# A change to a kernel

A Trainium2 kernel in raw Bass. Each change is traced through the code before it is run; then its result is given, and at the end why.

## The inputs

From the reference program:

~~~python
kernel_name = 'mk_gnn_ffn_d1_gnn_r8_3840d2'
~~~

The reference program's inputs, by name, type and shape:

~~~text
x: float32 [1250, 512]
src: int32 [41250]
dst: int32 [41250]
edge_weight: float32 [41250]
L0_gnn_w1: float32 [512, 512]
L0_gnn_w2: float32 [512, 512]
L0_gnn_w3: float32 [512, 512]
L0_gnn_b1: float32 [512]
L0_gnn_b2: float32 [512]
L0_gnn_b3: float32 [512]
L0_ffn_Wg: float32 [512, 8]
L0_ffn_bg: float32 [8]
L0_ffn_W1: float32 [8, 512, 256]
L0_ffn_b1: float32 [8, 256]
L0_ffn_W2: float32 [8, 256, 512]
L0_ffn_b2: float32 [8, 512]
~~~

## The kernel

This version passes the check below. Parts that the changes do not touch are left out, as marked.

~~~python
from contextlib import ExitStack
import numpy as np
import concourse.bass as bass
from concourse import mybir
ALU = mybir.AluOpType
ACT = mybir.ActivationFunctionType
F32 = mybir.dt.float32
I32 = mybir.dt.int32
U32 = mybir.dt.uint32
DVE = mybir.EngineType.DVE
PE = mybir.EngineType.PE
P = 128
GROUP = 3
WINDOW = 16
EPS = 1e-5
TOP_K = 2
CAP_TILES = 3
def split_shapes(n_nodes, n_edges):
    tiles = -(-n_nodes // P)
    tiles += tiles % 2
    pairs = tiles // 2
    groups = -(-n_edges // (P * GROUP))
    per_pair = -(-groups // pairs)
    per_pair += per_pair % 2
    return tiles, pairs, per_pair, per_pair * pairs
def gnn_moe_layer(nc, x, src, dst, first_dst, edge_w, w_gnn, b_gnn, wg, bg, w1, b1, w2, b2, out, y_rows, routes, n_nodes):
    D = x.shape[1]
    KD = D // P
    E, _, F = w1.shape
    KF = F // P
    T = x.shape[0] // P
    PAIRS = T // 2
    TOK = T * P
    NB = T
    GROUPS = first_dst.shape[1]
    EDGE_TILES = GROUPS * GROUP
    PER_PAIR = GROUPS // PAIRS
    COLS = NB * WINDOW
    WINDOWS = TOK // WINDOW
    ROUTES = E * T
    CAP = CAP_TILES * P
    assert D == 512 and COLS <= 512 and T % 2 == 0 and T >= 6 and PER_PAIR % 2 == 0 and E <= 8
    ctx = ExitStack()
    with ctx:
        def sb(name, shape, dt=F32):
            return ctx.enter_context(nc.sbuf_tensor(name, shape, dt))
        def ps(name, shape):
            return ctx.enter_context(nc.psum_tensor(name, shape, F32))
        def sem(name):
            return ctx.enter_context(nc.semaphore(name))
        ident = sb("ident", [P, P])
        iota = sb("iota", [P, COLS])
        ones = sb("ones", [P, P])
        ones_col = ones[:, 0:1]
        before = sb("before", [P, P])
        real = sb("real", [P, 1])
        unreal_row = sb("unreal_row", [P, TOP_K])
        token_i = sb("token_i", [P, T], I32)
        xs = sb("xs", [P, T, D])
        gate = sb("gate", [P, T, D])
        support = sb("support", [P, T, D])
        adj = sb("adj", [P, NB, TOK + WINDOW])
        adj_block = sb("adj_block", [P, TOK])
        adjT = sb("adjT", [P, 2, NB, P])
        wproj = sb("wproj", [P, 3 * KD * D])
        w_gnn_sb = wproj[:, :].rearrange("p (m k n) -> p m k n", m=3, k=KD)
        b2_sb = wproj[:, 0:E * D].rearrange("p (e d) -> p e d", e=E)
        b_gnn_sb = sb("b_gnn_sb", [P, 3, D])
        xn = sb("xn", [P, 2, D])
        xT = sb("xT", [P, 2, KD, P])
        pair = sb("pair", [P, 2, D])
        trans, keep = pair[:, 0, :], pair[:, 1, :]
        x1 = pair
        mv2 = sb("mv2", [P, 2, 2])
        std2 = sb("std2", [P, 2])
        norm2 = sb("norm2", [P, 2, 2])
        stats = sb("stats", [P, T, 6])
        mv = sb("mv", [P, T, 2])
        std = sb("std", [P, T])
        norm = sb("norm", [P, T, 2])
        src_i = sb("src_i", [P, EDGE_TILES], I32)
        dst_i = sb("dst_i", [P, EDGE_TILES], I32)
        base_i = sb("base_i", [P, GROUPS], I32)
        edge_w_sb = sb("edge_w_sb", [P, EDGE_TILES])
        src_lo = src_i[:, :].bitcast(F32)
        dst_f = dst_i[:, :].bitcast(F32)
        block_i = sb("block_i", [P, EDGE_TILES], I32)
        block_col = block_i[:, :].bitcast(F32)
        outside = sb("outside", [P, EDGE_TILES])
        below = sb("below", [P, EDGE_TILES])
        col = sb("col", [P, EDGE_TILES])
        strays = sb("strays", [P, 1])
        strays_i = sb("strays_i", [1, 1], I32)
        now = sb("now", [P, 3, PER_PAIR * GROUP])
        rows = sb("rows", [P, 2, GROUP, P])
        cols = sb("cols", [P, 2, GROUP, COLS])
        wg_sb = sb("wg_sb", [P, KD, E])
        bg_sb = sb("bg_sb", [P, E])
        b1_sb = sb("b1_sb", [P, KF, E])
        w1_sb = sb("w1_sb", [P, 2, KD, F])
        w2_sb = sb("w2_sb", [P, 2, KF, D])
        logits = sb("logits", [P, 2, E])
        best = sb("best", [P, 2, 8])
        best_i = sb("best_i", [P, 2, 8], U32)
        best_f = sb("best_f", [P, 2, TOP_K])
        odds = sb("odds", [P, 2])
        odds1 = sb("odds1", [P, 2])
        hit = sb("hit", [P, 2, TOP_K, E])
# ... lines 109 to 129 left out
        def carve(*shape):
            nonlocal taken
            size = int(np.prod(shape))
            a = room[:, taken:taken + size]
            taken += size
            return a
        y_in = carve(2, CAP_TILES, D).rearrange("p (u c d) -> p u c d", u=2, c=CAP_TILES)
        y_inT = carve(KD, CAP).rearrange("p (k n) -> p k n", k=KD)
        hT = carve(KF, CAP).rearrange("p (f n) -> p f n", f=KF)
        y_out = carve(2, CAP_TILES, D).rearrange("p (u c d) -> p u c d", u=2, c=CAP_TILES)
        bank = [ps(f"bank{i}", [P, 512]) for i in range(8)]
        turn_bank = bank[0:2]
        proj_bank = bank[2:5]
        edge_bank = bank[5:7]
        misc_bank = bank[7]
        agg_bank = bank[2:4]
        adj_bank = bank[4:7]
        in_bank = [bank[0], bank[1], bank[7]]
        up_bank = bank[2:4]
        down_bank = bank[4:7]
        s_x = sem("s_x")
        s_edges = sem("s_edges")
        s_wproj = sem("s_wproj")
        s_small = sem("s_small")
        s_expert = [sem("s_expert_even"), sem("s_expert_odd")]
        s_zero = sem("s_zero")
        s_const = sem("s_const")
        s_adj_zero = sem("s_adj_zero")
# ... lines 158 to 161 left out
        s_xn = sem("s_xn")
        s_turn = sem("s_turn")
        s_xT = sem("s_xT")
        s_proj = sem("s_proj")
        s_bank_free = [sem(f"s_bank{m}_free") for m in range(3)]
        s_support = sem("s_support")
        s_trans = sem("s_trans")
        s_trans_free = sem("s_trans_free")
        s_gate_in = sem("s_gate_in")
        s_gate = sem("s_gate")
        s_mix = sem("s_mix")
        s_onehot = sem("s_onehot")
        s_group = sem("s_group")
        s_flush = sem("s_flush")
        s_strays = sem("s_strays")
        s_count = sem("s_count")
        s_branch = sem("s_branch")
        s_redo = sem("s_redo")
        s_redo_onehot = sem("s_redo_onehot")
        s_redo_group = sem("s_redo_group")
        s_redo_flush = sem("s_redo_flush")
        s_now = sem("s_now")
        s_redo_copy = sem("s_redo_copy")
        s_rec2 = sem("s_rec2")
        s_adj_block = sem("s_adj_block")
# ... lines 187 to 244 left out
        def tile(a, t):
            return a[:, bass.ds(t, 1), :].rearrange("p a d -> p (a d)")
        def one(a, t, j):
            return a[:, bass.ds(t, 1), j]
        def settle(eng):
            eng.sem_inc(s_settled, 1)
        MORE = T - CAP_TILES
        def beyond_share(eng, kind, body):
            eng.wait_ge(s_over, 1)
            over = nc.values_load(over_i[0:1, 0:1], engines=[kind], min_val=0, max_val=1)
            with eng.If(over == 0):
                eng.nop()
            with eng.Else():
                body()
        @block.sync
        def _(sp):
            sp.dma_start(dst_i[:, :], dst).then_inc(s_edges, 16)
            sp.dma_start(base_i[:, :], first_dst.broadcast_to([P, GROUPS])).then_inc(s_edges, 16)
            sp.dma_start(src_i[:, :], src).then_inc(s_edges, 16)
            sp.dma_start(edge_w_sb[:, :], edge_w).then_inc(s_edges, 16)
            sp.dma_start(xs[:, :, :], x.rearrange("(t p) d -> p t d", p=P)).then_inc(s_x, 16)
            for m in range(3):
                sp.dma_start(w_gnn_sb[:, m, :, :], w_gnn[m].rearrange("(k p) n -> p k n", p=P)).then_inc(s_wproj, 16)
            for m in range(3):
                sp.dma_start(b_gnn_sb[:, m, :], b_gnn[m:m + 1, :].broadcast_to([P, D])).then_inc(s_small, 16)
            sp.dma_start(wg_sb[:, :, :], wg.rearrange("(k p) e -> p k e", p=P)).then_inc(s_small, 16)
            sp.dma_start(bg_sb[:, :], bg.broadcast_to([P, E])).then_inc(s_small, 16)
            sp.dma_start(b1_sb[:, :, :], b1).then_inc(s_small, 16)
            def load_expert(e, u):
                sp.dma_start(w1_sb[:, u, :, :],
                             w1[bass.ds(e, 1)].rearrange("a (k p) f -> p (a k) f", p=P)).then_inc(s_expert[u], 16)
                sp.dma_start(w2_sb[:, u, :, :],
                             w2[bass.ds(e, 1)].rearrange("a (k p) n -> p (a k) n", p=P)).then_inc(s_expert[u], 16)
# ... lines 278 to 286 left out
            sp.wait_ge(s_proj, 3 * T)
            sp.dma_start(b2_sb, b2.broadcast_to([P, E * D])).then_inc(s_b2, 16)
            with sp.Fori(0, PAIRS) as i:
                for u in range(2):
# ... lines 291 to 304 left out
            def load_more():
                sp.wait_ge(s_down, E * CAP_TILES)
                with sp.Fori(0, E) as e:
                    sp.wait_ge(s_more_down, e * MORE + 1)
                    sp.dma_start(w1_sb[:, 0, :, :],
                                 w1[bass.ds(e, 1)].rearrange("a (k p) f -> p (a k) f", p=P)).then_inc(s_more_expert, 16)
                    sp.dma_start(w2_sb[:, 0, :, :],
                                 w2[bass.ds(e, 1)].rearrange("a (k p) n -> p (a k) n", p=P)).then_inc(s_more_expert, 16)
# ... lines 313 to 316 left out
        def _(pool):
            pool.memset(ident[:, :], 0.0).then_inc(s_zero, 1)
            pool.iota(iota[:, :], [[1, COLS]], base=0, channel_multiplier=0,
                      allow_small_or_imprecise_dtypes=True).then_inc(s_const, 1)
            pool.memset(ones[:, :], 1.0).then_inc(s_const, 1)
            pool.wait_ge(s_zero, 1)
# ... lines 323 to 334 left out
            pool.wait_ge(s_zero, 2 + CAP_TILES)
            pool.iota(token_i[:, :], [[P, T]], base=0, channel_multiplier=1).then_inc(s_ahead, 1)
            nodes = n_nodes - (T - 1) * P
            pool.memset(real[:, :], 1.0).then_inc(s_zero, 1)
            pool.iota(unreal_row[:, :], [[1, TOP_K]], base=P * ROUTES, channel_multiplier=TOP_K,
                      allow_small_or_imprecise_dtypes=True).then_inc(s_zero, 1)
            pool.wait_ge(s_const, 3)
            pool.affine_select(out=before[:, :], in_=ones[:, :], compare_op=ALU.is_gt, fill=0.0,
# ... lines 343 to 348 left out
            with pool.Fori(0, PAIRS) as i:
                for u in range(2):
# ... lines 351 to 353 left out
                    pool.wait_ge(s_gate, t + 1)
                    pool.tensor_tensor(keep, trans, gt, ALU.mult).then_inc(s_mix, 1)
                    pool.wait_ge(s_mix, t * 2 + 1)
                    pool.tensor_tensor(keep, trans, keep, ALU.subtract).then_inc(s_mix, 1)
                    pool.wait_ge(s_mix, t * 2 + 2)
                    pool.tensor_tensor(xt, xt, keep, ALU.add).then_inc(s_trans_free, 1)
            def add_y(t, u):
                pool.wait_ge(s_y, t + 1)
                pool.tensor_tensor(tile(xs, t), x1[:, u, :], xn[:, u, :], ALU.add).then_inc(s_x1y, 1)
            def save_routes(t, u):
                pool.wait_ge(s_routed, t + 1)
                settle(pool)
                for j in range(TOP_K):
                    pool.indirect_dma_start(routes[:, :], bass.IndirectOffsetOnAxis(ap=row_i[:, u, j, :], axis=0),
                                            route[:, u, j, :], None).then_inc(s_route_saved[u], 16)
            add_y(0, 0)
            add_y(1, 1)
# ... lines 371 to 377 left out
            def get(e, i, u):
                pool.tensor_copy(get_token[:, u, :], table[:, bass.ds(e * T, CAP_TILES), 0]).then_inc(s_get_token, 1)
                pool.wait_ge(s_get_token, e + 1)
                settle(pool)
                for c in range(CAP_TILES):
                    pool.indirect_dma_start(y_in[:, u, c, :], None, y_rows[:, :],
                                            bass.IndirectOffsetOnAxis(ap=get_token[:, u, c:c + 1], axis=0)
                                            ).then_inc(s_got[u], 16)
            def put(e, i, u, first=False):
                pool.tensor_copy(put_token[:, u, :], table[:, bass.ds(e * T, CAP_TILES), 0]).then_inc(s_put_token, 1)
                pool.wait_ge(s_put_token, e + 1)
                pool.wait_ge(s_scaled, e * CAP_TILES + CAP_TILES)
                if not first:
                    pool.wait_ge(s_added[1 - u], (i + u) * (16 * CAP_TILES))
                pool.sem_inc(s_y_out_free, 1)
                for c in range(CAP_TILES):
                    pool.indirect_dma_start(out[:, :], bass.IndirectOffsetOnAxis(ap=put_token[:, u, c:c + 1], axis=0),
                                            y_out[:, u, c, :], None, compute_op=ALU.add).then_inc(s_added[u], 16)
            for u in range(2):
                pool.wait_ge(s_y_saved[u], 16 * PAIRS)
            pool.wait_ge(s_table, 16)
            get(0, 0, 0)
            get(1, 0, 1)
            pool.wait_ge(s_out, 16 * T)
            def put_and_get(i, u, first):
                e = i * 2 + u
                put(e, i, u, first)
                pool.wait_ge(s_in_turned, e * CAP_TILES + CAP_TILES)
                get(e + 2, i + 1, u)
            put_and_get(0, 0, True)
            put_and_get(0, 1, False)
            with pool.Fori(1, E // 2 - 1) as i:
                put_and_get(i, 0, False)
                put_and_get(i, 1, False)
            put(E - 2, E // 2 - 1, 0)
            put(E - 1, E // 2 - 1, 1)
            def move_more():
                for u in range(2):
                    pool.wait_ge(s_added[u], 16 * CAP_TILES * (E // 2))
                pool.wait_ge(s_in_turned, E * CAP_TILES)
                with pool.Fori(0, E) as e:
                    with pool.Fori(0, MORE) as c:
# ... lines 420 to 429 left out
                        pool.indirect_dma_start(out[:, :],
                                                bass.IndirectOffsetOnAxis(ap=get_token[:, 0, 0:1], axis=0),
                                                y_out[:, 0, 0, :], None, compute_op=ALU.add).then_inc(s_more_added, 16)
                        pool.wait_ge(s_more_added, n * 16 + 16)
            beyond_share(pool, mybir.EngineType.Pool, move_more)
        @block.scalar
        def _(act):
            act.sem_inc(s_bank_free[0], 1)
            def normalize(t, u):
                act.activation(xn[:, u, :], tile(xs, t), ACT.Identity,
                               bias=one(norm, t, 1), scale=one(norm, t, 0)).then_inc(s_xn, 1)
            def turned(u, done):
                act.activation(xT[:, u, :, :], turn_bank[u][:, :].rearrange("p (k n) -> p k n", k=KD),
                               ACT.Copy).then_inc(done, 1)
            act.wait_ge(s_var, 1)
            act.activation(std[:, :], mv[:, :, 1], ACT.Sqrt).then_inc(s_std, 1)
            act.wait_ge(s_norm, 1)
            act.preload_act_table(ACT.Sigmoid)
            normalize(0, 0)
            normalize(1, 1)
            act.wait_ge(s_turn, 1)
            turned(0, s_xT)
            def project_pair(i, last):
                for u in range(2):
                    t = i * 2 + u
                    act.wait_ge(s_proj, t * 3 + 1)
                    settle(act)
                    act.activation(tile(support, t), proj_bank[0][:, :], ACT.Copy).then_inc(s_support, 1)
                    act.wait_ge(s_support, t + 1)
                    act.sem_inc(s_bank_free[0], 1)
                    if not (last and u):
                        act.wait_ge(s_turn, t + 2)
                        turned(1 - u, s_xT)
                    act.wait_ge(s_gate_in, t + 1)
                    settle(act)
                    act.activation(tile(gate, t), tile(gate, t), ACT.Sigmoid).then_inc(s_gate, 1)
                    if not last:
                        normalize(t + 2, u)
            with act.Fori(0, PAIRS - 1) as i:
                project_pair(i, False)
            project_pair(PAIRS - 1, True)
            act.preload_act_table(ACT.Sqrt)
            def turned_adj(t, u):
                act.wait_ge(s_adj_turn, t + 1)
                for c in range(3):
                    n = min(4, NB - 4 * c)
                    ins = act.activation(adjT[:, u, 4 * c:4 * c + n, :],
                                         adj_bank[c][:, 0:n * P].rearrange("p (k n) -> p k n", n=P), ACT.Copy)
                ins.then_inc(s_adjT, 1)
            def normalize_y(i, u, more, route):
                t = i * 2 + u
# ... lines 481 to 486 left out
                act.activation(xn[:, u, :], x1[:, u, :], ACT.Identity,
                               bias=norm2[:, u, 1:2], scale=norm2[:, u, 0:1]).then_inc(s_y, 1)
                if route:
                    exp_gap(t - 1, 1 - u)
# ... lines 491 to 495 left out
            def exp_gap(t, u):
                act.wait_ge(s_gap, t + 1)
                act.activation(odds[:, u:u + 1], odds[:, u:u + 1], ACT.Exp).then_inc(s_odds, 1)
# ... lines 499 to 510 left out
            act.preload_act_table(ACT.Gelu)
            def turned_in(c, done):
                act.activation(y_inT[:, :, c * P:(c + 1) * P],
                               in_bank[c][:, :].rearrange("p (k n) -> p k n", k=KD), ACT.Copy).then_inc(done, 1)
            def gelu(e, n, done):
                for f in range(KF):
                    ins = act.activation(hT[:, f, 0:n], up_bank[f][:, 0:n], ACT.Gelu,
                                         bias=b1_sb[:, f, bass.ds(e, 1)])
                ins.then_inc(done, 1)
            with act.Fori(0, E) as e:
                for c in range(CAP_TILES):
# ... lines 522 to 526 left out
            def gelu_more():
                with act.Fori(0, E) as e:
                    with act.Fori(0, MORE) as c:
                        n = e * MORE + c
                        act.wait_ge(s_more_turned, n + 1)
                        turned_in(0, s_more_inT)
                        act.wait_ge(s_more_up, n + 1)
                        settle(act)
                        gelu(e, P, s_more_h)
            beyond_share(act, mybir.EngineType.Activation, gelu_more)
        @block.tensor
        def _(pe):
            def turn(u, done):
                for k in range(KD):
                    ins = pe.transpose(turn_bank[u][:, k * P:(k + 1) * P], xn[:, u, k * P:(k + 1) * P], ident[:, :])
                ins.then_inc(done, 1)
            def edge_products(bank, slot, done):
                for j in range(GROUP):
                    ins = pe.matmul(bank[:, 0:COLS], rows[:, slot, j, :], cols[:, slot, j, :],
                                    start=(j == 0), stop=(j == GROUP - 1))
                ins.then_inc(done, 1)
            pe.wait_ge(s_const, 3)
            pe.wait_ge(s_xn, 1)
            turn(0, s_turn)
            pe.wait_ge(s_wproj, 16 * 3)
            def project_pair(i, last):
                g = 0
                for u in range(2):
                    t = i * 2 + u
                    for m in range(3):
                        for k in range(KD):
                            if g < PER_PAIR:
                                pe.wait_ge(s_onehot, i * PER_PAIR + g + 1)
                                edge_products(edge_bank[g % 2], g % 2, s_group)
                                g += 1
                            if k == 0:
                                if m == 0:
                                    pe.wait_ge(s_xT, t + 1)
                                pe.wait_ge(s_bank_free[m], t + 1)
                            ins = pe.matmul(proj_bank[m][:, :], xT[:, u, k, :], w_gnn_sb[:, m, k, :],
                                            start=(k == 0), stop=(k == KD - 1))
                        ins.then_inc(s_proj, 1)
                        if m == 1 and not (last and u):
                            pe.wait_ge(s_xn, t + 2)
                            turn(1 - u, s_turn)
            with pe.Fori(0, PAIRS - 1) as i:
                project_pair(i, False)
            project_pair(PAIRS - 1, True)
            pe.wait_ge(s_strays, 1)
            pe.matmul(misc_bank[0:1, 0:1], strays[:, :], ones_col[:, :], start=True, stop=True).then_inc(s_count, 1)
            pe.wait_ge(s_branch, 1)
            found = nc.values_load(strays_i[0:1, 0:1], engines=[PE], min_val=0, max_val=1)
            with pe.If(found == 0):
                pe.nop()
            with pe.Else():
                with pe.Fori(0, WINDOWS) as w:
                    with pe.Fori(0, GROUPS) as g:
                        pe.wait_ge(s_redo_onehot, w * GROUPS + g + 1)
                        edge_products(edge_bank[0], 0, s_redo_group)
            def turn_adj(t):
                pe.wait_ge(s_adj_block, t + 1)
                for k in range(NB):
                    ins = pe.transpose(adj_bank[k // 4][:, (k % 4) * P:(k % 4 + 1) * P],
                                       adj_block[:, k * P:(k + 1) * P], ident[:, :])
                ins.then_inc(s_adj_turn, 1)
            def aggregate(t, u):
                pe.wait_ge(s_adjT, t + 1)
                pe.wait_ge(s_agg_free, t + 1)
                for k in range(NB):
                    ins = pe.matmul(agg_bank[u][:, :], adjT[:, u, k, :], support[:, k, :],
                                    start=(k == 0), stop=(k == NB - 1))
                ins.then_inc(s_agg, 1)
            def turn_y(t, u, placed):
                pe.wait_ge(s_y, t + 1)
                turn(u, s_turn2)
                pe.wait_ge(s_yT, t + 1)
                if placed:
                    pe.wait_ge(s_placing, t)
                for k in range(KD):
                    ins = pe.matmul(misc_bank[:, 256 + u * E:256 + (u + 1) * E], xT[:, u, k, :], wg_sb[:, k, :],
                                    start=(k == 0), stop=(k == KD - 1))
                ins.then_inc(s_logits, 1)
            def rank_tile_of(t, u, first):
                pe.wait_ge(s_chosen, t + 1)
                ins = pe.matmul(misc_bank[:, 320:320 + E], before[:, :], chosen[:, u, :], start=True, stop=first)
                if not first:
                    ins = pe.matmul(misc_bank[:, 320:320 + E], ones[:, :], chosen_sum[:, 1 - u, :],
                                    start=False, stop=True)
                ins.then_inc(s_rank, 1)
# ... lines 616 to 646 left out
            def turn_in(e, i, u):
                pe.wait_ge(s_got[u], i * (16 * CAP_TILES) + 16 * CAP_TILES)
                for c in range(CAP_TILES):
                    turn_rows(y_in[:, u, c, :], in_bank[c], s_in_turned)
            def turn_rows(y_tile, to, done):
                for k in range(KD):
                    ins = pe.transpose(to[:, k * P:(k + 1) * P], y_tile[:, k * P:(k + 1) * P], ident[:, :])
                ins.then_inc(done, 1)
            def up(u, n, done):
                for f in range(KF):
                    for k in range(KD):
                        ins = pe.matmul(up_bank[f][:, 0:n], w1_sb[:, u, k, f * P:(f + 1) * P],
                                        y_inT[:, k, 0:n], start=(k == 0), stop=(k == KD - 1))
                ins.then_inc(done, 1)
            def down(u, c, done):
                for f in range(KF):
                    ins = pe.matmul(down_bank[c][:, :], hT[:, f, c * P:(c + 1) * P], w2_sb[:, u, f, :],
                                    start=(f == 0), stop=(f == KF - 1))
                ins.then_inc(done, 1)
            def expert(i, u, last):
                e = i * 2 + u
                pe.wait_ge(s_expert[u], i * 32 + 32)
                pe.wait_ge(s_y_inT, e * CAP_TILES + CAP_TILES)
                up(u, CAP, s_up)
                if not last:
                    turn_in(e + 1, i + u, 1 - u)
                pe.wait_ge(s_h, e + 1)
                for c in range(CAP_TILES):
                    pe.wait_ge(s_taken, e * CAP_TILES + c + 1)
                    down(u, c, s_down)
# ... lines 677 to 698 left out
        def _(dve):
# ... lines 700 to 709 left out
            def link(ins):
                chained[0] += 1
                ins.then_inc(s_chain, 1)
                dve.wait_ge(s_chain, chained[0])
# ... lines 714 to 724 left out
            def columns():
                link(dve.tensor_scalar(outside[:, :], col[:, :], float(WINDOW), None, ALU.is_ge))
                link(dve.tensor_scalar(below[:, :], col[:, :], 0.0, None, ALU.is_lt))
                link(dve.tensor_tensor(outside[:, :], outside[:, :], below[:, :], ALU.add))
            columns()
            link(dve.tensor_tensor(col[:, :], col[:, :], block_col, ALU.add))
            dve.tensor_reduce(strays[:, :], outside[:, :], mybir.AxisListType.X, ALU.max).then_inc(s_strays, 1)
            link(dve.scalar_tensor_tensor(col[:, :], outside[:, :], float(2 * TOK), col[:, :], ALU.mult, ALU.add))
            dve.wait_ge(s_x, 16)
            for t in range(T):
                ins = dve.bn_stats(stats[:, t, :], xs[:, t, :])
            link(ins)
            for t in range(T):
                ins = dve.bn_aggr(mv[:, t, :], stats[:, t, :])
            link(ins)
            dve.tensor_scalar(mv[:, :, 1], mv[:, :, 1], EPS, None, ALU.add).then_inc(s_var, 1)
            dve.wait_ge(s_std, 1)
            link(dve.reciprocal(norm[:, :, 0], std[:, :]))
            dve.scalar_tensor_tensor(norm[:, :, 1], mv[:, :, 0], -1.0, norm[:, :, 0],
                                     ALU.mult, ALU.mult).then_inc(s_norm, 1)
            def onehots(slot, picked, first, done):
                for j in range(GROUP):
                    c = first + j
                    dve.tensor_scalar(rows[:, slot, j, :], iota[:, 0:P], picked[:, 0, c:c + 1],
                                      picked[:, 1, c:c + 1], ALU.is_equal, ALU.mult)
                    ins = dve.tensor_scalar(cols[:, slot, j, :], iota[:, :], picked[:, 2, c:c + 1],
                                            None, ALU.is_equal)
                ins.then_inc(done, 1)
            def add_to_adj(bank, first, done):
                window = adj[:, :, bass.ds(first, WINDOW)]
                dve.tensor_tensor(window, bank[:, 0:COLS].rearrange("p (b w) -> p b w", w=WINDOW), window,
                                  ALU.add).then_inc(done, 1)
            dve.wait_ge(s_const, 3)
            dve.wait_ge(s_adj_zero, 1)
            dve.sem_inc(s_flush, 1)
            def pair_of_tiles(i):
                for a, edges in enumerate((src_lo, edge_w_sb[:, :], col[:, :])):
                    ins = dve.tensor_copy(now[:, a, :], edges[:, bass.ds(i * (PER_PAIR * GROUP), PER_PAIR * GROUP)])
                ins.then_inc(s_now, 1)
                dve.wait_ge(s_now, i + 1)
                def flush(g):
                    n = i * PER_PAIR + g
                    dve.wait_ge(s_group, n + 1)
                    dve.wait_ge(s_flush, n + 1)
                    first = nc.values_load(base_i[0:1, bass.ds(n, 1)], engines=[DVE], min_val=0, max_val=TOK,
                                           skip_runtime_bounds_check_because="destinations are nodes")
                    add_to_adj(edge_bank[g % 2], first, s_flush)
                def take_trans(u):
                    t = i * 2 + u
                    dve.wait_ge(s_proj, t * 3 + 2)
                    dve.wait_ge(s_trans_free, t + 1)
                    dve.tensor_tensor(trans, proj_bank[1][:, :], b_gnn_sb[:, 1, :], ALU.add).then_inc(s_trans, 1)
                    dve.wait_ge(s_trans, t + 1)
                    dve.sem_inc(s_bank_free[1], 1)
                def take_gate(u):
                    t = i * 2 + u
                    dve.wait_ge(s_proj, t * 3 + 3)
                    dve.tensor_tensor(tile(gate, t), proj_bank[2][:, :], b_gnn_sb[:, 2, :],
                                      ALU.add).then_inc(s_gate_in, 1)
                    dve.wait_ge(s_gate_in, t + 1)
                    dve.sem_inc(s_bank_free[2], 1)
                for g in range(PER_PAIR):
                    if g >= 2:
                        flush(g - 2)
                    onehots(g % 2, now, g * GROUP, s_onehot)
                    if g == 9:
                        take_trans(0)
                    if g == 13:
                        take_gate(0)
                take_trans(1)
                flush(PER_PAIR - 2)
                flush(PER_PAIR - 1)
                take_gate(1)
            dve.wait_ge(s_filled, 16 * 3)
            dve.wait_ge(s_small, 16 * 6)
            with dve.Fori(0, PAIRS) as i:
                pair_of_tiles(i)
            dve.wait_ge(s_count, 1)
            dve.tensor_scalar(strays_i[:, :], misc_bank[0:1, 0:1], 1.0, None, ALU.min).then_inc(s_branch, 1)
            dve.wait_ge(s_branch, 1)
            found = nc.values_load(strays_i[0:1, 0:1], engines=[DVE], min_val=0, max_val=1)
            with dve.If(found == 0):
                dve.nop()
            with dve.Else():
                dve.memset(adj[:, :, :], 0.0).then_inc(s_redo, 1)
                dve.wait_ge(s_redo, 1)
                with dve.Fori(0, WINDOWS) as w:
                    dve.tensor_copy(col[:, :], dst_f).then_inc(s_redo, 1)
                    dve.wait_ge(s_redo, w * 6 + 2)
                    dve.tensor_scalar(outside[:, :], col[:, :], float(WINDOW), None, ALU.is_ge)
                    dve.tensor_scalar(below[:, :], col[:, :], 0.0, None, ALU.is_lt).then_inc(s_redo, 1)
                    dve.wait_ge(s_redo, w * 6 + 3)
                    dve.tensor_tensor(outside[:, :], outside[:, :], below[:, :], ALU.add).then_inc(s_redo, 1)
                    dve.wait_ge(s_redo, w * 6 + 4)
                    dve.tensor_tensor(col[:, :], col[:, :], block_col, ALU.add).then_inc(s_redo, 1)
                    dve.wait_ge(s_redo, w * 6 + 5)
                    dve.scalar_tensor_tensor(col[:, :], outside[:, :], float(2 * TOK), col[:, :],
                                             ALU.mult, ALU.add)
                    dve.tensor_scalar(dst_f, dst_f, -float(WINDOW), None, ALU.add).then_inc(s_redo, 2)
                    dve.wait_ge(s_redo, w * 6 + 7)
                    settle(dve)
                    with dve.Fori(0, GROUPS) as g:
                        n = w * GROUPS + g
                        for a, edges in enumerate((src_lo, edge_w_sb[:, :], col[:, :])):
                            ins = dve.tensor_copy(now[:, a, 0:GROUP], edges[:, bass.ds(g * GROUP, GROUP)])
                        ins.then_inc(s_redo_copy, 1)
                        dve.wait_ge(s_redo_copy, n + 1)
                        onehots(0, now, 0, s_redo_onehot)
                        dve.wait_ge(s_redo_group, n + 1)
                        add_to_adj(edge_bank[0], w * WINDOW, s_redo_flush)
                        dve.wait_ge(s_redo_flush, n + 1)
            def stage(t):
                dve.tensor_copy(adj_block[:, :], adj[:, bass.ds(t, 1), 0:TOK].rearrange("p a n -> p (a n)")
                                ).then_inc(s_adj_block, 1)
            dve.wait_ge(s_flush, GROUPS + 1)
            dve.wait_ge(s_trans_free, T + 1)
            stage(0)
            dve.wait_ge(s_adj_turn, 1)
            stage(1)
            def choose(t, u, first, last):
                step = t * 8
                dve.wait_ge(s_logits, t + 1)
                dve.tensor_tensor(logits[:, u, :], misc_bank[:, 256 + u * E:256 + (u + 1) * E], bg_sb[:, :],
                                  ALU.add).then_inc(s_pick, 1)
                dve.wait_ge(s_pick, step + 1)
                settle(dve)
                dve.max(best[:, u, :], logits[:, u, :]).then_inc(s_pick, 1)
                dve.wait_ge(s_pick, step + 2)
                settle(dve)
                dve.max_index(best_i[:, u, :], best[:, u, :], logits[:, u, :]).then_inc(s_pick, 1)
                dve.tensor_tensor(odds[:, u:u + 1], best[:, u, 1:2], best[:, u, 0:1], ALU.subtract).then_inc(s_gap, 1)
                dve.wait_ge(s_pick, step + 3)
                dve.tensor_copy(best_f[:, u, :], best_i[:, u, 0:TOP_K]).then_inc(s_pick, 1)
                dve.wait_ge(s_pick, step + 4)
                dve.tensor_tensor(hit[:, u, :, :], iota[:, 0:E].unsqueeze(1).broadcast_to([P, TOP_K, E]),
                                  best_f[:, u, :].unsqueeze(2).broadcast_to([P, TOP_K, E]),
                                  ALU.is_equal).then_inc(s_pick, 1)
                dve.wait_ge(s_pick, step + 5)
                dve.tensor_tensor(chosen[:, u, :], hit[:, u, 0, :], hit[:, u, 1, :], ALU.add).then_inc(s_pick, 1)
                dve.wait_ge(s_pick, step + 6)
                if last:
                    dve.tensor_scalar(chosen[:, u, :], chosen[:, u, :], real[:, :], None, ALU.mult).then_inc(s_pick, 1)
                    dve.wait_ge(s_pick, step + 7)
                if first:
                    dve.tensor_copy(chosen_sum[:, u, :], chosen[:, u, :]).then_inc(s_chosen, 1)
# ... lines 870 to 873 left out
                if not last:
                    dve.sem_inc(s_pick, 2)
            def place(i, u, saved, last):
                t = i * 2 + u
                step = t * 5
# ... lines 879 to 881 left out
                dve.tensor_tensor(hit_rank[:, u, :, :], hit[:, u, :, :],
                                  misc_bank[:, 320:320 + E].unsqueeze(1).broadcast_to([P, TOP_K, E]),
                                  ALU.mult).then_inc(s_placing, 1)
                dve.tensor_scalar(first_col[:, u, :], best_f[:, u, :], float(T), None, ALU.mult)
                dve.tensor_copy(route[:, u, :, 0], token_i[:, bass.ds(t, 1)].broadcast_to([P, TOP_K]))
                dve.wait_ge(s_odds, t + 1)
                dve.tensor_scalar(odds1[:, u:u + 1], odds[:, u:u + 1], 1.0, None, ALU.add).then_inc(s_place, 1)
                dve.wait_ge(s_place, step + 1)
                dve.tensor_reduce(rank[:, u, :], hit_rank[:, u, :, :], mybir.AxisListType.X, ALU.add)
                dve.reciprocal(route_score[:, u, 0, 1:2], odds1[:, u:u + 1]).then_inc(s_place, 1)
                dve.wait_ge(s_place, step + 2)
                dve.tensor_tensor(route_score[:, u, 1, 1:2], route_score[:, u, 0, 1:2], odds[:, u:u + 1], ALU.mult)
                dve.tensor_copy(rank_i[:, u, :], rank[:, u, :]).then_inc(s_place, 1)
                dve.wait_ge(s_place, step + 3)
                dve.scalar_tensor_tensor(row[:, u, :], rank[:, u, :], float(ROUTES), first_col[:, u, :],
                                         ALU.mult, ALU.add)
                dve.tensor_scalar(rank_tile_i[:, u, :], rank_i[:, u, :], 7, None,
                                  ALU.logical_shift_right).then_inc(s_place, 1)
                dve.wait_ge(s_place, step + 4)
                dve.tensor_copy(rank_tile[:, u, :], rank_tile_i[:, u, :]).then_inc(s_place, 1)
                dve.wait_ge(s_place, step + 5)
                if last:
                    link_last = dve.scalar_tensor_tensor(row[:, u, :], rank_tile[:, u, :], -float(P * ROUTES - 1),
# ... lines 905 to 907 left out
                    dve.scalar_tensor_tensor(row_i[:, u, :, 0], row[:, u, :], real[:, :], unreal_row[:, :],
                                             ALU.mult, ALU.add).then_inc(s_routed, 1)
                else:
                    dve.scalar_tensor_tensor(row_i[:, u, :, 0], rank_tile[:, u, :], -float(P * ROUTES - 1),
                                             row[:, u, :], ALU.mult, ALU.add).then_inc(s_routed, 1)
            def finish(i, u, more, now_place, now_choose):
                t = i * 2 + u
# ... lines 915 to 925 left out
                dve.wait_ge(s_agg_free, t + 3)
                dve.scalar_tensor_tensor(x1t, x1t, 0.0, gt, ALU.max, ALU.mult).then_inc(s_relu, 1)
                dve.wait_ge(s_relu, t + 1)
                dve.tensor_tensor(x1t, xt, x1t, ALU.add).then_inc(s_x1, 1)
# ... lines 930 to 934 left out
                dve.wait_ge(s_ln, t * 2 + 2)
                dve.tensor_scalar(mv2[:, u, 1:2], mv2[:, u, 1:2], EPS, None, ALU.add).then_inc(s_var2, 1)
                dve.wait_ge(s_std2, t + 1)
                dve.reciprocal(norm2[:, u, 0:1], std2[:, u:u + 1]).then_inc(s_rec2, 1)
                dve.wait_ge(s_rec2, t + 1)
                dve.scalar_tensor_tensor(norm2[:, u, 1:2], mv2[:, u, 0:1], -1.0, norm2[:, u, 0:1],
                                         ALU.mult, ALU.mult).then_inc(s_norm2, 1)
                if now_choose:
                    choose(t - 1, 1 - u, now_choose == 1, False)
# ... lines 944 to 957 left out
            link(dve.tensor_reduce(most[:, :], misc_bank[0:1, 384:384 + E], mybir.AxisListType.X, ALU.max))
            dve.tensor_scalar(over_i[:, :], most[:, :], float(CAP), None, ALU.is_gt).then_inc(s_over, 1)
            def add_b2(e, bank_c, out_c, done):
                dve.tensor_tensor(out_c, bank_c[:, :], b2_sb[:, bass.ds(e, 1), :].rearrange("p a d -> p (a d)"),
                                  ALU.add).then_inc(done, 1)
            def scale(column, out_c, done):
                dve.tensor_scalar(out_c, out_c, table_score[:, bass.ds(column, 1), 1], None,
                                  ALU.mult).then_inc(done, 1)
# ... lines 966 to 977 left out
            def scale_more():
                for u in range(2):
                    dve.wait_ge(s_added[u], 16 * CAP_TILES * (E // 2))
                with dve.Fori(0, E) as e:
                    with dve.Fori(0, MORE) as c:
                        n = e * MORE + c
                        dve.wait_ge(s_more_down, n + 2)
                        add_b2(e, down_bank[0], y_out[:, 0, 0, :], s_more_taken)
                        dve.wait_ge(s_more_taken, n + 2)
                        scale(e * T + c + CAP_TILES, y_out[:, 0, 0, :], s_more_scaled)
            beyond_share(dve, DVE, scale_more)
def kernel(x, src, dst, edge_weight, L0_gnn_w1, L0_gnn_w2, L0_gnn_w3, L0_gnn_b1, L0_gnn_b2, L0_gnn_b3,
# ... lines 990 to 997 left out
    def by_tile(a):
        return np.ascontiguousarray(a.reshape(groups * GROUP, P).T)
# ... lines 1000 to 1018 left out
    args = {
        name: nc.dram_tensor(f"in_{name}", a.shape, mybir.dt.from_np(a.dtype), kind="ExternalInput").ap()
        for name, a in arrays.items()
    }
    rows = (tiles + CAP_TILES) * P
    out = nc.dram_tensor("out", (rows, d), F32, kind="ExternalOutput").ap()
    y_rows = nc.dram_tensor("y_rows", (rows, d), F32, kind="Internal").ap()
    routes = nc.dram_tensor("routes", (P * e * tiles + P * TOP_K, 2), I32, kind="Internal").ap()
# ... lines 1027 to 1030 left out
~~~

## The check

Each version is built for the chip and then run in the instruction-level simulator with its race detector on. The run must end, and the outputs must be finite and agree with the reference within bounds. A version can fail by a data race, a semaphore race, a deadlock, NaN or inf, wrong values, a read of memory that it has not written, or a refusal by the build. The simulator fills memory that was never written with NaN and refuses most reads of bytes that still belong to an earlier tile.

## Change 1, to the kernel above

~~~diff
--- before.py
+++ after.py
@@ -14,6 +14,7 @@
 WINDOW = 16
 EPS = 1e-5
 TOP_K = 2
+SLOTS = 3
 CAP_TILES = 3
 def split_shapes(n_nodes, n_edges):
     tiles = -(-n_nodes // P)
@@ -60,7 +61,6 @@
         gate = sb("gate", [P, T, D])
         support = sb("support", [P, T, D])
         adj = sb("adj", [P, NB, TOK + WINDOW])
-        adj_block = sb("adj_block", [P, TOK])
         adjT = sb("adjT", [P, 2, NB, P])
         wproj = sb("wproj", [P, 3 * KD * D])
         w_gnn_sb = wproj[:, :].rearrange("p (m k n) -> p m k n", m=3, k=KD)
@@ -78,22 +78,21 @@
         mv = sb("mv", [P, T, 2])
         std = sb("std", [P, T])
         norm = sb("norm", [P, T, 2])
+        edges = sb("edges", [P, 4 * EDGE_TILES])
+        edge_w_sb, outside, below, col = (edges[:, n * EDGE_TILES:(n + 1) * EDGE_TILES] for n in range(4))
+        adj_block = edges[:, 0:TOK]
         src_i = sb("src_i", [P, EDGE_TILES], I32)
         dst_i = sb("dst_i", [P, EDGE_TILES], I32)
         base_i = sb("base_i", [P, GROUPS], I32)
-        edge_w_sb = sb("edge_w_sb", [P, EDGE_TILES])
         src_lo = src_i[:, :].bitcast(F32)
         dst_f = dst_i[:, :].bitcast(F32)
         block_i = sb("block_i", [P, EDGE_TILES], I32)
         block_col = block_i[:, :].bitcast(F32)
-        outside = sb("outside", [P, EDGE_TILES])
-        below = sb("below", [P, EDGE_TILES])
-        col = sb("col", [P, EDGE_TILES])
         strays = sb("strays", [P, 1])
         strays_i = sb("strays_i", [1, 1], I32)
         now = sb("now", [P, 3, PER_PAIR * GROUP])
-        rows = sb("rows", [P, 2, GROUP, P])
-        cols = sb("cols", [P, 2, GROUP, COLS])
+        rows = sb("rows", [P, SLOTS, GROUP, P])
+        cols = sb("cols", [P, SLOTS, GROUP, COLS])
         wg_sb = sb("wg_sb", [P, KD, E])
         bg_sb = sb("bg_sb", [P, E])
         b1_sb = sb("b1_sb", [P, KF, E])
@@ -140,8 +139,9 @@
         bank = [ps(f"bank{i}", [P, 512]) for i in range(8)]
         turn_bank = bank[0:2]
         proj_bank = bank[2:5]
-        edge_bank = bank[5:7]
+        edge_bank = bank[5:8]
         misc_bank = bank[7]
+        count_bank = bank[0]
         agg_bank = bank[2:4]
         adj_bank = bank[4:7]
         in_bank = [bank[0], bank[1], bank[7]]
@@ -171,6 +171,7 @@
         s_gate = sem("s_gate")
         s_mix = sem("s_mix")
         s_onehot = sem("s_onehot")
+        s_weighted = sem("s_weighted")
         s_group = sem("s_group")
         s_flush = sem("s_flush")
         s_strays = sem("s_strays")
@@ -401,9 +402,9 @@
             pool.wait_ge(s_out, 16 * T)
             def put_and_get(i, u, first):
                 e = i * 2 + u
-                put(e, i, u, first)
                 pool.wait_ge(s_in_turned, e * CAP_TILES + CAP_TILES)
                 get(e + 2, i + 1, u)
+                put(e, i, u, first)
             put_and_get(0, 0, True)
             put_and_get(0, 1, False)
             with pool.Fori(1, E // 2 - 1) as i:
@@ -450,21 +451,37 @@
             act.wait_ge(s_turn, 1)
             turned(0, s_xT)
             def project_pair(i, last):
-                for u in range(2):
+                def keep_support(u):
                     t = i * 2 + u
                     act.wait_ge(s_proj, t * 3 + 1)
                     settle(act)
                     act.activation(tile(support, t), proj_bank[0][:, :], ACT.Copy).then_inc(s_support, 1)
                     act.wait_ge(s_support, t + 1)
                     act.sem_inc(s_bank_free[0], 1)
-                    if not (last and u):
-                        act.wait_ge(s_turn, t + 2)
-                        turned(1 - u, s_xT)
+                def keep_turned(u):
+                    act.wait_ge(s_turn, i * 2 + u + 2)
+                    turned(1 - u, s_xT)
+                def open_gate(u):
+                    t = i * 2 + u
                     act.wait_ge(s_gate_in, t + 1)
                     settle(act)
                     act.activation(tile(gate, t), tile(gate, t), ACT.Sigmoid).then_inc(s_gate, 1)
                     if not last:
                         normalize(t + 2, u)
+                steps = {5: (keep_support, 0), 10: (keep_turned, 0), 15: (open_gate, 0), 17: (keep_support, 1)}
+                for g in range(PER_PAIR):
+                    act.wait_ge(s_onehot, i * PER_PAIR + g + 1)
+                    for j in range(GROUP):
+                        c = g * GROUP + j
+                        ins = act.activation(rows[:, g % SLOTS, j, :], rows[:, g % SLOTS, j, :], ACT.Copy,
+                                             scale=now[:, 1, c:c + 1])
+                    ins.then_inc(s_weighted, 1)
+                    if g in steps:
+                        step, u = steps[g]
+                        step(u)
+                if not last:
+                    keep_turned(1)
+                open_gate(1)
             with act.Fori(0, PAIRS - 1) as i:
                 project_pair(i, False)
             project_pair(PAIRS - 1, True)
@@ -556,8 +573,8 @@
                     for m in range(3):
                         for k in range(KD):
                             if g < PER_PAIR:
-                                pe.wait_ge(s_onehot, i * PER_PAIR + g + 1)
-                                edge_products(edge_bank[g % 2], g % 2, s_group)
+                                pe.wait_ge(s_weighted, i * PER_PAIR + g + 1)
+                                edge_products(edge_bank[g % SLOTS], g % SLOTS, s_group)
                                 g += 1
                             if k == 0:
                                 if m == 0:
@@ -573,7 +590,7 @@
                 project_pair(i, False)
             project_pair(PAIRS - 1, True)
             pe.wait_ge(s_strays, 1)
-            pe.matmul(misc_bank[0:1, 0:1], strays[:, :], ones_col[:, :], start=True, stop=True).then_inc(s_count, 1)
+            pe.matmul(count_bank[0:1, 0:1], strays[:, :], ones_col[:, :], start=True, stop=True).then_inc(s_count, 1)
             pe.wait_ge(s_branch, 1)
             found = nc.values_load(strays_i[0:1, 0:1], engines=[PE], min_val=0, max_val=1)
             with pe.If(found == 0):
@@ -742,14 +759,19 @@
             link(dve.reciprocal(norm[:, :, 0], std[:, :]))
             dve.scalar_tensor_tensor(norm[:, :, 1], mv[:, :, 0], -1.0, norm[:, :, 0],
                                      ALU.mult, ALU.mult).then_inc(s_norm, 1)
-            def onehots(slot, picked, first, done):
+            def onehots(slot, first):
+                dve.tensor_tensor(rows[:, slot, :, :], iota[:, 0:P].unsqueeze(1).broadcast_to([P, GROUP, P]),
+                                  now[:, 0, first:first + GROUP].unsqueeze(2).broadcast_to([P, GROUP, P]),
+                                  ALU.is_equal)
+                dve.tensor_tensor(cols[:, slot, :, :], iota[:, :].unsqueeze(1).broadcast_to([P, GROUP, COLS]),
+                                  now[:, 2, first:first + GROUP].unsqueeze(2).broadcast_to([P, GROUP, COLS]),
+                                  ALU.is_equal).then_inc(s_onehot, 1)
+            def weighted_onehots():
                 for j in range(GROUP):
-                    c = first + j
-                    dve.tensor_scalar(rows[:, slot, j, :], iota[:, 0:P], picked[:, 0, c:c + 1],
-                                      picked[:, 1, c:c + 1], ALU.is_equal, ALU.mult)
-                    ins = dve.tensor_scalar(cols[:, slot, j, :], iota[:, :], picked[:, 2, c:c + 1],
-                                            None, ALU.is_equal)
-                ins.then_inc(done, 1)
+                    dve.tensor_scalar(rows[:, 0, j, :], iota[:, 0:P], now[:, 0, j:j + 1], now[:, 1, j:j + 1],
+                                      ALU.is_equal, ALU.mult)
+                    ins = dve.tensor_scalar(cols[:, 0, j, :], iota[:, :], now[:, 2, j:j + 1], None, ALU.is_equal)
+                ins.then_inc(s_redo_onehot, 1)
             def add_to_adj(bank, first, done):
                 window = adj[:, :, bass.ds(first, WINDOW)]
                 dve.tensor_tensor(window, bank[:, 0:COLS].rearrange("p (b w) -> p b w", w=WINDOW), window,
@@ -768,7 +790,7 @@
                     dve.wait_ge(s_flush, n + 1)
                     first = nc.values_load(base_i[0:1, bass.ds(n, 1)], engines=[DVE], min_val=0, max_val=TOK,
                                            skip_runtime_bounds_check_because="destinations are nodes")
-                    add_to_adj(edge_bank[g % 2], first, s_flush)
+                    add_to_adj(edge_bank[g % SLOTS], first, s_flush)
                 def take_trans(u):
                     t = i * 2 + u
                     dve.wait_ge(s_proj, t * 3 + 2)
@@ -784,13 +806,14 @@
                     dve.wait_ge(s_gate_in, t + 1)
                     dve.sem_inc(s_bank_free[2], 1)
                 for g in range(PER_PAIR):
-                    if g >= 2:
-                        flush(g - 2)
-                    onehots(g % 2, now, g * GROUP, s_onehot)
+                    if g >= SLOTS:
+                        flush(g - SLOTS)
+                    onehots(g % SLOTS, g * GROUP)
                     if g == 9:
                         take_trans(0)
                     if g == 13:
                         take_gate(0)
+                flush(PER_PAIR - 3)
                 take_trans(1)
                 flush(PER_PAIR - 2)
                 flush(PER_PAIR - 1)
@@ -800,7 +823,7 @@
             with dve.Fori(0, PAIRS) as i:
                 pair_of_tiles(i)
             dve.wait_ge(s_count, 1)
-            dve.tensor_scalar(strays_i[:, :], misc_bank[0:1, 0:1], 1.0, None, ALU.min).then_inc(s_branch, 1)
+            dve.tensor_scalar(strays_i[:, :], count_bank[0:1, 0:1], 1.0, None, ALU.min).then_inc(s_branch, 1)
             dve.wait_ge(s_branch, 1)
             found = nc.values_load(strays_i[0:1, 0:1], engines=[DVE], min_val=0, max_val=1)
             with dve.If(found == 0):
@@ -829,7 +852,7 @@
                             ins = dve.tensor_copy(now[:, a, 0:GROUP], edges[:, bass.ds(g * GROUP, GROUP)])
                         ins.then_inc(s_redo_copy, 1)
                         dve.wait_ge(s_redo_copy, n + 1)
-                        onehots(0, now, 0, s_redo_onehot)
+                        weighted_onehots()
                         dve.wait_ge(s_redo_group, n + 1)
                         add_to_adj(edge_bank[0], w * WINDOW, s_redo_flush)
                         dve.wait_ge(s_redo_flush, n + 1)
~~~

### Trace

1. Hunks in order.
 - `SLOTS = 3` is a new constant.
 - The tensor `adj_block` goes. A new `edges` [P, 4*EDGE_TILES] holds `edge_w_sb`, `outside`, `below` and `col`, and `adj_block = edges[:, 0:TOK]` lies over them.
 - `rows` and `cols` grow from 2 to 3 slots.
 - `edge_bank` becomes banks 5, 6, 7; `count_bank` is bank 0.
 - `s_weighted` is added.
 - Pool's `put_and_get` runs `get` before `put`.
 - ACT's `project_pair` multiplies `rows` by `now[:, 1, c]` and does its old work at g = 5, 10, 15, 17 and after the loop.
 - PE waits on `s_weighted` and uses slot g % 3.
 - The stray count goes to bank 0.
 - DVE's `onehots` becomes two `tensor_tensor`s; the redo path gets `weighted_onehots`; `flush` runs three behind, with an added `flush(PER_PAIR - 3)`.

2. Aliasing of `edges`. Can `adj_block` overwrite live edge data? `stage(0)` is the first write, on DVE, after `pair_of_tiles`, the redo branch and `dve.wait_ge(s_flush, GROUPS + 1)`. The readers of `col`, `edge_w_sb`, `outside` and `below` are DVE instructions issued before that; the copies into `now` are followed by `wait_ge(s_now, i + 1)`. ACT reads `now`, not `edge_w_sb`. The load of `edge_w_sb` finished before those copies could be right (the `s_edges` wait is in lines left out). The loop variable `edges` is local to `pair_of_tiles` and to DVE's `_`, and the slices were made before either. No live overlap.

3. Size of the alias. Does 4 * EDGE_TILES reach TOK? EDGE_TILES = PER_PAIR * (T/2) * 3, so the test is 6 * PER_PAIR * T >= 128 * T, or PER_PAIR >= 22 (it is even). `if g < PER_PAIR` has 3 * 2 * 4 = 24 places, so 22 or 24 fits. The step at g = 17 needs 18 or more. The old code needs at least 14 for `take_gate(0)`. The input shapes settle it: 1250 nodes give T = 10 and 5 pairs, and 41250 edges give 108 groups, so `split_shapes` returns 22 a pair. As a rough check, a 384-edge group against a 16-node window suits about 32 edges a node, and 32 gives 128 * 32 * 2 / 384 = 21.3, rounded up to 22. With 22 and T = 10: 1320 columns against 1280. The trace goes on with 22.

4. Space. With T = 10, `rows` adds 1536 bytes, `cols` 3 * 160 * 4 = 1920, and `adj_block` returns 5120; the sum shrinks.

5. Ring of three on DVE, ACT and PE. g = 0, 1, 2: DVE fills slots 0 to 2 with no flush; ACT weights each after `act.wait_ge(s_onehot, i * PER_PAIR + g + 1)`; PE multiplies after `s_weighted`. g = 3: DVE first runs `flush(0)`, which waits `s_group` 1, so PE has read slot 0, and ACT's write of it came before that. The bank is read by `add_to_adj` before `onehots` of g = 3 increments `s_onehot`, so PE's group 3 meets an emptied bank 5. g = 21: `flush(18)`. After the loop 19, 20 and 21 are flushed, each once and in order, so `s_flush` still steps n + 1. The next pair starts at slot 0 with everything flushed.
 `cols` reaches PE through DVE → `s_onehot` → ACT → `s_weighted`. The increment is on the `cols` instruction, the later of two on a strict FIFO engine. ACT increments on the last of its three products.

6. `now`. Could DVE refill it for pair i+1 while ACT reads the scale? The refill follows `flush(21)`, which waits `s_group`; PE's product waited `s_weighted`; ACT had read by then. Ordered.

7. ACT's steps as a possible cycle. Number PE's places s = u * 12 + m * 4 + k.
 - g = 5: `keep_support(0)` needs the end of s = 3; groups 0 to 5 are weighted, so PE gets there.
 - g = 10: `keep_turned(0)` needs the transpose after s = 7; 0 to 10 are weighted. That transpose's `s_xn` t + 2 was met by the previous pair's `open_gate(1)`, or by `normalize(1, 1)` at the start.
 - DVE at g = 9: `take_trans(0)` needs the end of s = 7, and `s_trans_free` from Pool, which needs the previous tile's gate, finished in the previous pair.
 - DVE at g = 13: `take_gate(0)` needs the end of s = 11; it does not hang on ACT's step at 15, and ACT can weight 11 after step 10.
 - g = 15: `open_gate(0)` needs that `take_gate(0)`.
 - g = 17: `keep_support(1)` needs the end of s = 15. PE at s = 12 needs `s_xT` t + 2 from step 10 and `s_bank_free[0]` from step 5.
 - PE after s = 19 needs `s_xn` from step 15; s = 16 and 20 need the banks freed by DVE at 9 and 13.
 - Tail: `flush(19)` needs group 19, which PE runs at s = 19; `take_trans(1)` needs the end of s = 19 and the gate of step 15. `keep_turned(1)` and `open_gate(1)` follow.
 No cycle forms.

8. Buffers moved with those steps. `normalize(t + 2, 1)` overwrites `xn[:, 1]`; ACT waited on its transpose in `keep_turned(0)`. `turned(0)` overwrites `xT[:, 0]` after `s_turn`, which PE increments after tile t's products; the Trainium skill's TensorE page says matmuls complete in program order. In the last pair `keep_turned(1)` is skipped, as `last and u` did.

9. Banks 7 and 0. Does bank 7 collide with `misc_bank`? The first misc write shown is the logits product, behind `s_y`, which comes from DVE work after all flushes. Bank 0 for the count: tile T-2 was its last transpose, and PE waited `s_xT` for it before the last pair. DVE reads the count before `s_branch`; the next `turn` into bank 0 lies behind `s_y`. The move also keeps the count out of bank 7, where the last flushes could still be reading. The PSUM page warns that two engines on one bank and quadrant at once raise a collision; these waits separate them.

10. Operands. `tensor_tensor` takes step-0 broadcasts of iota and of `now[:, 0, first:first + GROUP]`, the form `hit` uses; all SBUF, fp32, partition 0, so no quadrant mismatch. An ACTIVATE takes a [P, 1] scale pointer, and a Copy multiplied by it gives weight or 0, as `ALU.mult` did. Whether the builder treats Copy's scale specially is not printed. In place, input and output are the same elements.

11. Redo path. `weighted_onehots` uses slot 0 and `s_redo_onehot`; PE's `edge_products(edge_bank[0], 0, s_redo_group)` matches. ACT takes no part there, and weights are not applied twice.

12. Pool's reorder. `get(e + 2)` waits `s_in_turned` for expert e, which PE raises inside expert e - 1, before that expert's `down`. So it does not need `put(e)`; `put(e - 1)` has already run and raised `s_y_out_free`. `y_in[:, u]` and `get_token[:, u]` are free since PE waited `s_got[u]` before its transposes. `put` keeps its own waits on `s_scaled` and `s_added`. Parts of `move_more` are left out; it waits for all `s_added` and `s_in_turned` first.

13. Weighing. The riskiest new access is ACT rewriting `rows[:, g % SLOTS]` between DVE and PE; `pe.wait_ge(s_weighted, i * PER_PAIR + g + 1)` and `flush(g - SLOTS)` close it. PER_PAIR below 22 would be a fault (alias too short, or below 18 a hang), but the printed input shapes and `split_shapes` give 22. The forecast is a pass.

Verdict before the run: it passes the check (chance of passing: 83 in 100).

### Result

The version passed the check.

## Why change 1 passed

A near version failed with a data race:

~~~text
PsumBankConflict: PSUM bank conflict (core 0): DVE READ(bank7) and the earlier PE WRITE(bank7) both use PSUM bank 7, partitions 0-31, and nothing orders them: the earlier instruction is PE instruction #491 and engine DVE is only synchronized with PE instructions through #483.
Prior Instruction I-1515 :  PE Matmult wait:S[s_strays]>=1 out=[dt.float32@bank7_set:[[512, 1], [1, 1]]] in=[dt.float32@ones_set:[[128, 128], [1, 1]], dt.float32@strays_set:[[1, 128], [1, 1]]] start_tensor_calc=True stop_tensor_calc=True tile_size=(128, 32) tile_position=(0, 0)  update:S[s_count]++1
[cut]
~~~

From that version to this one:

~~~diff
--- before.py
+++ after.py
@@ -142,4 +142,5 @@
         edge_bank = bank[5:8]
         misc_bank = bank[7]
+        count_bank = bank[0]
         agg_bank = bank[2:4]
         adj_bank = bank[4:7]
@@ -590,5 +591,5 @@
             project_pair(PAIRS - 1, True)
             pe.wait_ge(s_strays, 1)
-            pe.matmul(misc_bank[0:1, 0:1], strays[:, :], ones_col[:, :], start=True, stop=True).then_inc(s_count, 1)
+            pe.matmul(count_bank[0:1, 0:1], strays[:, :], ones_col[:, :], start=True, stop=True).then_inc(s_count, 1)
             pe.wait_ge(s_branch, 1)
             found = nc.values_load(strays_i[0:1, 0:1], engines=[PE], min_val=0, max_val=1)
@@ -823,5 +824,5 @@
                 pair_of_tiles(i)
             dve.wait_ge(s_count, 1)
-            dve.tensor_scalar(strays_i[:, :], misc_bank[0:1, 0:1], 1.0, None, ALU.min).then_inc(s_branch, 1)
+            dve.tensor_scalar(strays_i[:, :], count_bank[0:1, 0:1], 1.0, None, ALU.min).then_inc(s_branch, 1)
             dve.wait_ge(s_branch, 1)
             found = nc.values_load(strays_i[0:1, 0:1], engines=[DVE], min_val=0, max_val=1)
~~~

Giving the edge ring a third bank, `edge_bank = bank[5:8]`, puts it on bank 7, which `misc_bank` also names. The place most easily broken is the stray count. PE issues it after its last `project_pair`, behind only `pe.wait_ge(s_strays, 1)`, and DVE raises `s_strays` before its pair loop starts. Nothing there waits for DVE's last flushes. With `misc_bank` as target, the count could write bank 7 while DVE's `add_to_adj(edge_bank[g % SLOTS], first, s_flush)` still reads it.

The near version's message shows this: a DVE READ of bank 7, and an earlier PE Matmult with `wait:S[s_strays]>=1` and `update:S[s_count]++1`, nothing ordering them. The DVE instruction is cut off; it is likely a flush of a group with g % 3 = 2, since the later read of the count waits `s_count`.

`count_bank = bank[0]`, with the matmul and DVE's `tensor_scalar` both moved to it, keeps it right. Bank 0's last reader before the count is ACT's `turned`, whose `s_xT` increment PE awaited. The rule, that two engines on one bank and quadrant must be ordered, is in the PSUM page and in the message. In the kernel before the change the edge ring was banks 5 and 6, so a count in bank 7 met no flush.

On a chip. No chip run of this version is shown, and a pass in the simulator leaves that open.

The trace in hindsight. The forecast was right. Step 9 decided it: it saw that moving the count keeps it "out of bank 7, where the last flushes could still be reading", which is the near version's fault, and it closed bank 0 by the `s_xT` wait. Steps 5 and 7 close the ring and the possible cycle; recounted with 22 groups, places 0 to 23 and the steps at 5, 10, 15 and 17 agree. One detail of step 9 is off: PE's `s_xT` wait for tile T-2 is not before the last pair but inside it, after its first edge group; it still comes before the count, so the conclusion holds.

Step 3 rested on PER_PAIR = 22 and T = 10, which the printed input shapes and `split_shapes` give. The pass settles that `edges` is long enough for `adj_block` and that the ring does not hang. It also settles step 10's doubt on Copy's scale, in the simulator. Steps 2 and 12 leaned partly on left-out lines.

To carry over. When a PSUM ring takes in another bank, list every other name for that bank, and check that each matmul into it waits for the ring's last reader, not merely for its own operands.
